# A change to a kernel

A Trainium2 kernel in raw Bass. Each change is traced through the code before it is run; then its result is given, and at the end why.

## The inputs

From the reference program:

~~~python
kernel_name = 'mk_adaln_d2_jaxref_r8_1b7aad'
~~~

The reference program's inputs, by name, type and shape:

~~~text
L0_attn_x: float32 [2, 1024, 128]
L0_attn_Wq: float32 [128, 128]
L0_attn_Wk: float32 [128, 128]
L0_attn_Wv: float32 [128, 128]
L0_ffn_cn_w1: float32 [128, 128]
L0_ffn_cn_b1: float32 [128]
L0_ffn_cn_w2: float32 [128, 64]
L0_ffn_cn_b2: float32 [64]
L0_ffn_cn_w3: float32 [64, 32]
L0_ffn_cn_b3: float32 [32]
L0_ffn_cn_w4: float32 [32, 1]
L0_ffn_cn_b4: float32 [1]
L0_ffn_gc_w1: float32 [128, 64]
L0_ffn_gc_b1: float32 [64]
L0_ffn_gc_w2: float32 [64, 32]
L0_ffn_gc_b2: float32 [32]
L0_ffn_gc_w3: float32 [32, 1]
L0_ffn_gc_b3: float32 [1]
L0_ffn_adaptive_range: float32 [1]
L0_c: float32 [2, 128]
L0_wmod: float32 [128, 768]
L1_attn_norm_w: float32 [2, 128]
L1_attn_in_proj_w: float32 [2, 512, 128]
L1_attn_conv_w: float32 [2, 256, 4]
L1_attn_conv_b: float32 [2, 256]
L1_attn_x_proj_w: float32 [2, 40, 256]
L1_attn_dt_w: float32 [2, 256, 8]
L1_attn_dt_b: float32 [2, 256]
L1_attn_A_log: float32 [2, 256, 16]
L1_attn_Dp: float32 [2, 256]
L1_attn_out_w: float32 [2, 128, 256]
L1_ffn_ln_gamma: float32 [128]
L1_ffn_ln_beta: float32 [128]
L1_ffn_router_w: float32 [128, 8]
L1_ffn_gate_up_w: float32 [8, 128, 1024]
L1_ffn_down_w: float32 [8, 512, 128]
L1_ffn_shared_gate_up_w: float32 [128, 256]
L1_ffn_shared_down_w: float32 [128, 128]
L1_c: float32 [2, 128]
L1_wmod: float32 [128, 768]
~~~

## The kernel

This version passes the check below. Parts that the changes do not touch are left out, as marked.

~~~python
from contextlib import ExitStack
import numpy as np
import concourse.bass as bass
from concourse import mybir
# ... lines 5 to 10 stand in the diff
P = 128
NB = 2
S = 1024
D = 128
TOK = NB * S
NT = TOK // P
TB = S // P
CH = 512
NC = TOK // CH
H, HD = 16, 8
BH = NB * H
DI, DS, DTR, KW = 256, 16, 8, 4
NBLK = DI // P
# ... lines 24 to 29 stand in the diff
NCK = 1 + (S - P) // STEP
assert P + (NCK - 1) * STEP == S
EPS = 1e-5
BETA = 0.6
CPL_COLS = ("cn_b1", "cn_b2", "cn_b3", "cn_w4", "cn_b4", "gc_b1", "gc_b2", "gc_w3", "gc_b3", "adaptive_range")
class Sig:
    def __init__(self, nc, ctx, name):
        self.sem = ctx.enter_context(nc.semaphore(name))
        self.n = 0
    def up(self, by=1):
        self.n += by
        return self.sem, by
    def at(self):
        return self.sem, self.n
class Ring:
    def __init__(self, nc, ctx):
        self.full = [ctx.enter_context(nc.semaphore(f"bank_full{k}")) for k in range(8)]
        self.free = [ctx.enter_context(nc.semaphore(f"bank_free{k}")) for k in range(8)]
        self.used = [0] * 8
        self.tiles, self.first, self.turn = [], 0, 0
    def bind(self, tiles, first=0):
        self.tiles, self.first, self.turn = tiles, first, 0
    def take(self):
        i = self.turn % len(self.tiles)
        self.turn += 1
        k = self.first + i
        use = self.used[k]
        self.used[k] += 1
        return Bank(self.tiles[i], (self.free[k], use), (self.full[k], use + 1), (self.free[k], use + 1))
class Bank:
    def __init__(self, ps, open_, full, left):
        self.ps, self.open, self.full, self.left = ps, open_, full, left
def wait_from(engine, sem, n):
    if n > 0:
        engine.wait_ge(sem, n)
def build(nc, A, out):
    ctx = ExitStack()
    with ctx:
        K = Kernel(nc, ctx, A, out)
# ... lines 69 to 74 left out
class Kernel:
    def __init__(self, nc, ctx, A, out):
        self.nc, self.ctx, self.A, self.out = nc, ctx, A, out
        self.pe, self.ve, self.ac, self.po, self.sp = nc.tensor, nc.vector, nc.scalar, nc.gpsimd, nc.sync
        self.ring = Ring(nc, ctx)
    def sb(self, scope, name, shape, dt=F32):
        return scope.enter_context(self.nc.sbuf_tensor(name, shape, dt))
    def banks(self, scope, name, n, first=0, wide=1):
        shape = [P, CH] if wide == 1 else [P, wide, CH]
        return [scope.enter_context(self.nc.psum_tensor(f"{name}{k}", shape, F32)) for k in range(n)]
    def sig(self, name):
        return Sig(self.nc, self.ctx, name)
# ... lines 87 to 93 left out
    def constants(self):
        A, ctx, pe, ve, ac, po, sp = self.A, self.ctx, self.pe, self.ve, self.ac, self.po, self.sp
        sb = lambda n, s, d=F32: self.sb(ctx, n, s, d)
        self.X = sb("x", [P, NT, D])
        self.HT = sb("h_t", [P, TOK])
        self.N = sb("normed", [P, NT, D])
        self.ident = sb("ident", [P, P])
        self.identb = sb("identb", [P, P], BF16)
        self.half = sb("minus_half", [P, NT])
# ... lines 103 to 111 left out
        self.mrow = [sb(f"mod_row{l}", [P, NB, 6, D]) for l in range(2)]
# ... lines 113 to 115 left out
        self.in_k = self.sig("in_ident")
        self.in_w = self.sig("in_weights")
# ... lines 118 to 121 left out
        self.ln_stats, self.ln_aggr, self.ln_eps, self.ln_root, self.normed = (
            self.sig(n) for n in ("ln_stats", "ln_aggr", "ln_eps", "ln_root", "normed"))
        self.mod_v, self.mod_g = self.sig("mod_vector"), self.sig("mod_gpsimd")
        for l in range(2):
            ac.dma_start(self.cT[l][:], A[f"cT{l}"]).then_inc(*self.in_c[l].up(16))
            ac.dma_start(self.wmod[l][:], A[f"L{l}_wmod"]).then_inc(*self.in_c[l].up(16))
        for b in range(NB):
            sp.dma_start(self.X[:, b * TB:(b + 1) * TB, :],
                         A["L0_attn_x"][b].rearrange("(k p) d -> p k d", p=P)).then_inc(*self.in_x[b].up(16))
        sp.dma_start(self.ident[:], A["k_ident"]).then_inc(*self.in_k.up(16))
        po.memset(self.half[:], -0.5).then_inc(*self.const_set.up())
        self.half_set = self.const_set.at()
        ac.wait_ge(*self.in_k.at())
        ac.activation(self.identb[:], self.ident[:], ACT.Copy).then_inc(*self.identb_set.up())
    def ac_silu_c(self, l):
        self.ac.wait_ge(*self.in_c[l].at())
        self.ac.activation(self.sil[l][:], self.cT[l][:], ACT.Silu).then_inc(*self.silu_c.up())
    def pe_mod_cols(self, l):
        pe, bank = self.pe, self.ring.take()
# ... lines 141 to 149 left out
        ve, m, step = self.ve, self.mcol[l], self.col_step
# ... lines 151 to 171 left out
        pe, ve, ac = self.pe, self.ve, self.ac
# ... lines 173 to 193 left out
    def po_finish_rows(self, l, rows_in):
        po, step, n = self.po, self.gate_rows, NB * D
        row = lambda i: self.mrow[l][:, :, i, :]
# ... lines 197 to 204 left out
        po = self.po
# ... lines 206 to 211 left out
    def layer_norm(self, src, ready):
        ve = self.ve
        def ve_stats(b):
            for m in ready[b]:
                ve.wait_ge(*m)
            tiles = range(b * TB, (b + 1) * TB)
# ... lines 218 to 234 left out
    def turn(self, normed, scale, bias, extra=(), to=None):
        pe, ve, ac = self.pe, self.ve, self.ac
        def pe_turn(c, bank):
            wait_from(pe, *bank.open)
            for j in range(4):
                pe.wait_ge(*normed[4 * c + j])
                mm = pe.transpose(bank.ps[:, j * P:(j + 1) * P], self.N[:, 4 * c + j, :], self.ident[:])
            mm.then_inc(bank.full[0], 1)
        def ac_turn(c, bank, dst):
            for m in extra:
                ac.wait_ge(*m)
            ac.wait_ge(*bank.full)
            ac.activation(dst, bank.ps[:], ACT.Identity, scale=scale(c // 2),
                          bias=bias(c // 2) if bias else 0.0).then_inc(bank.left[0], 1)
        def ve_turn(c, bank, dst):
            for m in extra:
                ve.wait_ge(*m)
            ve.wait_ge(*bank.full)
            if bias:
                ve.tensor_scalar(dst, bank.ps[:], scale(c // 2), bias(c // 2), ALU.mult, ALU.add).then_inc(
                    bank.left[0], 1)
            else:
                ve.tensor_scalar(dst, bank.ps[:], scale(c // 2), None, ALU.mult).then_inc(bank.left[0], 1)
        done = []
        pe.wait_ge(*self.in_k.at())
        for c in range(NC):
            bank = self.ring.take()
            pe_turn(c, bank)
            (ac_turn, ve_turn)[c % 2](c, bank, to(c) if to else self.HT[:, c * CH:(c + 1) * CH])
            done.append(bank.left)
        return done
    PARTS = ((0, TB), (TB, 3 * TB // 2), (3 * TB // 2, NT))
    def add_gated(self, src, l, i, ready):
        ve, po = self.ve, self.po
        def gated(engine, step, lo, hi, marks):
            b, n = lo // TB, hi - lo
            for m in marks:
                engine.wait_ge(*m)
            row = self.mrow[l][:, b, i:i + 1, :].to_broadcast([P, n, D])
            engine.tensor_tensor(src[:, lo:hi, :], src[:, lo:hi, :], row, ALU.mult).then_inc(*step.up())
            engine.wait_ge(*step.at())
            engine.tensor_tensor(self.X[:, lo:hi, :], self.X[:, lo:hi, :], src[:, lo:hi, :], ALU.add).then_inc(
                *step.up())
            return step.at()
        done = []
        for k, (lo, hi) in enumerate(self.PARTS):
            done.append(gated(po, self.mod_g, lo, hi, ready[k]) if k == 2 else gated(ve, self.mod_v, lo, hi, ready[k]))
        return done
    def mod_rows(self, dst, src, l, shift, normed):
        ve, po = self.ve, self.po
        def shifted(engine, step, lo, hi):
            b, n = lo // TB, hi - lo
            row = lambda i: self.mrow[l][:, b, i:i + 1, :].to_broadcast([P, n, D])
# ... lines 288 to 294 left out
        for k, (lo, hi) in enumerate(self.PARTS):
            done.append(shifted(po, self.mod_g, lo, hi) if k == 2 else shifted(ve, self.mod_v, lo, hi))
        return done
    def attention(self):
        nc, A, pe, ve, ac, po, sp = self.nc, self.A, self.pe, self.ve, self.ac, self.po, self.sp
        with ExitStack() as scope:
# ... lines 301 to 343 left out
            SC = float(HD) ** -0.5
# ... lines 345 to 615 left out
        A, pe, ve, ac, sp = self.A, self.pe, self.ve, self.ac, self.sp
# ... lines 617 to 797 left out
    def mamba(self):
        nc, A, pe, ve, ac, po, sp = self.nc, self.A, self.pe, self.ve, self.ac, self.po, self.sp
        with ExitStack() as scope:
# ... lines 801 to 885 left out
            for l in range(NL):
                with ExitStack() as pre:
                    self.ring.bind(self.banks(pre, f"m{l}_ps", 4))
                    wide = [pre.enter_context(nc.psum_tensor(f"m{l}_wide{k}", [P, S], F32)) for k in range(2)]
# ... lines 890 to 900 left out
        ve, step = self.ve, self.tri_set
# ... lines 902 to 912 left out
        ve, ac = self.ve, self.ac
        N, ssq = self.N, self.stat[:, :, 0]
# ... lines 915 to 931 left out
    def mamba_inputs(self, l, wide, xm_ready, rms, in_w):
        pe, ve, ac, po, sp = self.pe, self.ve, self.ac, self.po, self.sp
        N, hp, xb, zs, delta, du, dr = self.N, self.hp, self.xb, self.zs, self.delta, self.du, self.dr
        iw, xw, cw, cb, dtw, nw, ring = self.iw, self.xw, self.cw, self.cb, self.dtw, self.nw, self.ring
# ... lines 936 to 942 left out
        normed = []
# ... lines 944 to 950 left out
        ht = self.turn(normed, lambda b: nw[:, l:l + 1], None, (in_w,),
                       to=lambda c: hp[:, chunk[c][0], KW - 1 + chunk[c][1]:KW - 1 + chunk[c][1] + CH])
# ... lines 953 to 958 left out
        conv, low, mids, read_low, dx = {}, {}, {}, {}, {}
# ... lines 960 to 1106 left out
        def pe_du_turn(b, c, n, bank):
# ... lines 1108 to 1110 left out
            for i in range(n):
                for blk in range(NBLK):
                    lo, to = (c + i) * STEP, i * DI + blk * P
# ... lines 1114 to 1169 left out
        def turn_time(b):
            bank = ring.take()
            pe_b_turn(b, bank)
            ready = [ve_b_turn(b, bank)]
# ... lines 1174 to 1178 left out
            banks = []
# ... lines 1180 to 1183 left out
        for c in range(NC):
# ... lines 1185 to 1187 left out
            summed = ve_taps(c, bank)
# ... lines 1189 to 1207 left out
        for engine in (pe, ac, po, ve, sp):
            for m in last:
                engine.wait_ge(*m)
    def mamba_out(self, l, last_y):
        pe, ve, ring = self.pe, self.ve, self.ring
        zs, ow = self.zs, self.ow
        def pe_out(c, bank):
# ... lines 1215 to 1217 left out
            for j in range(4):
                t = 4 * c + j
                b, off = t // TB, (t % TB) * P
# ... lines 1221 to 1236 left out
    def mamba_scan(self, l):
        nc, pe, ve, ac, po, sp = self.nc, self.pe, self.ve, self.ac, self.po, self.sp
        with ExitStack() as scope:
            vps = [scope.enter_context(nc.psum_tensor(f"v{l}_{k}", [P, S], F32)) for k in range(NBLK)]
            hps = scope.enter_context(nc.psum_tensor(f"h{l}", [P, S], F32))
            yps = scope.enter_context(nc.psum_tensor(f"y{l}", [P, S], F32))
# ... lines 1243 to 1252 left out
            def sp_c_row(b, n):
# ... lines 1254 to 1256 left out
                sp.dma_start(csb[g % 3][:], self.c_dram[l, b, n:n + 1, :].to_broadcast([P, S])).then_inc(
                    *c_in[g % 3].up(16))
            def ac_filter(b, n):
                g = state(b, n)
                wait_from(ac, vmm.sem, NBLK * (g - 2))
                for c in range(NCK):
                    lo = c * STEP + DS if c else 0
                    w = ac.activation(wf[g % 3][:, lo:c * STEP + P], tri[min(c, 1)][:], ACT.Copy,
                                      scale=self.bT[b][:, c, n:n + 1])
                w.then_inc(*wset.up())
            def ac_decay(b, n):
                for blk in range(NBLK):
                    u = NBLK * state(b, n) + blk
                    wait_from(ac, hs.sem, u - 3)
                    ac.activation(da[u % 4], delta[:, blk, b, :], ACT.Exp,
                                  scale=am[:, l, blk, n:n + 1]).then_inc(*decay.up())
# ... lines 1273 to 1278 left out
            def po_skip(b):
                wait_from(po, gated.sem, NBLK * (NB * l + b))
                po.tensor_scalar(yacc, xb[:, 1, b, :], self.dp[:, l, 1:2], None, ALU.mult).then_inc(*skip.up())
# ... lines 1282 to 1290 left out
            def ve_scan(b, n, blk):
# ... lines 1292 to 1296 left out
                ve.tensor_tensor_scan((hps[:], hh)[blk], da[u % 4], vps[blk][:], 0.0, ALU.mult, ALU.add).then_inc(*hs.up())
            def ve_output(b, n):
# ... lines 1299 to 1302 left out
                ve.tensor_tensor(yp[0], hps[:], csb[g % 3][:], ALU.mult).then_inc(*ys.up())
            def po_output(b, n):
# ... lines 1305 to 1308 left out
                po.tensor_tensor(yp[1], hh, csb[g % 3][:], ALU.mult).then_inc(*yg.up())
# ... lines 1310 to 1313 left out
                po.tensor_tensor(yacc, yacc, yp[1], ALU.add).then_inc(*added.up())
            def pe_sum(b, n):
                pe.wait_ge(ys.sem, state(b, n) + 1)
                for c in range(2):
                    mm = pe.matmul(yps[:, c * CH:(c + 1) * CH], self.ident[:], yp[0][:, c * CH:(c + 1) * CH],
                                   start=False, stop=(n == DS - 1), skip_group_check=True)
                mm.then_inc(*ysum.up())
            def ve_gate(b, blk):
                ve.wait_ge((ysum, added)[blk].sem, state(b, DS - 1) + 1)
                y = (yps[:], yacc)[blk]
                ve.tensor_tensor(zs[:, blk, b, :], zs[:, blk, b, :], y, ALU.mult).then_inc(*gated.up())
# ... lines 1325 to 1334 left out
            for g, (b, n) in enumerate(states):
# ... lines 1336 to 1354 left out
                if g + 1 < len(states):
                    pe_momentum(*states[g + 1], 1)
            for blk in range(NBLK):
                y_ready[NB - 1] = ve_gate(NB - 1, blk)
            return y_ready
    def experts(self):
        nc, A, pe, ve, ac, po, sp = self.nc, self.A, self.pe, self.ve, self.ac, self.po, self.sp
        with ExitStack() as scope:
            sb = lambda n, s, d=F32: self.sb(scope, n, s, d)
            in_w = self.in_w
            gam, bet = sb("ln_gamma", [P, 1]), sb("ln_beta", [P, 1])
            rw, iota = sb("router_w", [P, E]), sb("iota", [P, E])
            sgu, sdn = sb("shared_gate_up", [P, 2 * P]), sb("shared_down", [P, D])
# ... lines 1368 to 1573 stand in the diff
        for b in range(NB):
            for m in marks[b]:
                sp.wait_ge(*m)
            sp.dma_start(self.out[b].rearrange("(k p) d -> p k d", p=P),
                         self.X[:, b * TB:(b + 1) * TB, :]).then_inc(*stored.up(16))
        sp.wait_ge(*stored.at())
def _layout(inputs):
    f = {k: np.ascontiguousarray(v) for k, v in inputs.items()}
    a = {"L0_attn_x": f["L0_attn_x"]}
    for l in range(2):
        a[f"cT{l}"] = f[f"L{l}_c"].T
        a[f"L{l}_wmod"] = f[f"L{l}_wmod"]
    for n in "qkv":
# ... lines 1587 to 1603 left out
    a["out_wT"] = m["out_w"].transpose(2, 0, 1).reshape(NBLK, P, NL, D).transpose(1, 0, 2, 3)
# ... lines 1605 to 1607 left out
    a["gate_up_w"] = f["L1_ffn_gate_up_w"]
    a["down_w"] = f["L1_ffn_down_w"].reshape(E, FB, P, D).transpose(0, 2, 1, 3)
# ... lines 1610 to 1615 left out
    for to, frm, sign in ((0, 2, 1.0), (1, 3, -1.0), (2, 0, -1.0), (3, 1, 1.0)):
# ... lines 1617 to 1619 left out
    a["k_iota"] = np.tile(np.arange(E, dtype=np.float32), (P, 1))
# ... lines 1621 to 1632 left out
~~~

## The check

Each version is built for the chip and then run in the instruction-level simulator with its race detector on. The run must end, and the outputs must be finite and agree with the reference within bounds. A version can fail by a data race, a semaphore race, a deadlock, NaN or inf, wrong values, a read of memory that it has not written, or a refusal by the build. The simulator fills memory that was never written with NaN and refuses most reads of bytes that still belong to an earlier tile.

## Change 1, to the kernel above

~~~diff
--- before.py
+++ after.py
@@ -5,6 +5,7 @@
 F32 = mybir.dt.float32
 BF16 = mybir.dt.bfloat16
 U32 = mybir.dt.uint32
+I32 = mybir.dt.int32
 ALU = mybir.AluOpType
 ACT = mybir.ActivationFunctionType
 AX_X = mybir.AxisListType.X
@@ -24,6 +25,7 @@
 NL = 2
 E, FF = 8, 512
 FB = FF // P
+NTILE = (2 * TOK + E * (P - 1)) // P
 R2 = 2 * DS
 LOW = slice(3 * R2, 3 * R2 + DTR)
 STEP = P - DS
@@ -1368,206 +1370,414 @@
             for t, n in ((gam, "ln_gamma"), (bet, "ln_beta"), (rw, "router_w"), (iota, "k_iota"),
                          (sgu, "shared_gate_up_w"), (sdn, "shared_down_w")):
                 ac.dma_start(t[:], A[n]).then_inc(*in_w.up(16))
-            gu = [sb(f"gate_up{s}", [P, 2 * FF]) for s in range(2)]
-            dn = [sb(f"down{s}", [P, FB, D]) for s in range(2)]
+            gu_all = sb("gate_up_all", [P, E * 2 * FF])
+            dn_all = sb("down_all", [P, E * FF])
+            gu = [sb(f"gate_up{s}", [P, 2 * FF]) for s in range(3)]
+            dn = [sb(f"down{s}", [P, FF]) for s in range(3)]
             hm = sb("moe_in", [P, NT, D])
-            acc = sb("moe_out", [P, NT, D])
+            acc = sb("moe_shared", [P, NT, D])
             lg = sb("logits", [P, NT, E])
             top = sb("top_values", [P, NT, 8])
             idx = sb("top_index", [P, NT, 8], U32)
             idf = sb("top_index_f", [P, NT, 8])
-            comb = sb("combine", [P, E, NT])
-            e2, w1, w2 = sb("exp_second", [P, NT]), sb("weight1", [P, NT]), sb("weight2", [P, NT])
+            e2, wt = sb("exp_second", [P, NT]), sb("weights", [P, 2 * NT])
             mk = [sb(f"mask{i}", [P, NT, E]) for i in range(2)]
-            gc = [sb(f"gate{i}", [P, CH]) for i in range(2)]
-            sg = [sb(f"silu_gate{i}", [P, CH]) for i in range(2)]
-            act = [sb(f"hidden{i}", [P, FB, CH]) for i in range(2)]
-            got = [self.sig(f"expert_in{s}") for s in range(2)]
-            gu_mm, clip, gate, hid, dn_mm, summed = (
-                self.sig(n) for n in ("gate_up_mm", "clipped", "gate_silu", "hidden", "down_mm", "summed"))
-            sh_gate, top_step, exp2 = (self.sig(n) for n in ("shared_silu", "top_step", "exp_second_done"))
-            def sp_fetch(e, s):
-                wait_from(sp, dn_mm.sem, NC * (e - 1))
-                sp.dma_start(gu[s][:], A["gate_up_w"][e:e + 1].rearrange("a d f -> (a d) f")).then_inc(*got[s].up(16))
-                sp.dma_start(dn[s][:], A["down_w"][e:e + 1].rearrange("a p k d -> (a p) k d")).then_inc(*got[s].up(16))
-            sp_fetch(0, 0)
+            both, off = sb("mask_both", [P, NT, E]), sb("offset", [P, E, NT])
+            tot, inc, first = (sb(n, [P, E, NT]) for n in ("tile_count", "count_to", "not_first"))
+            more, nte, end, base = sb("more_tiles", [P, E, NT]), *(sb(n, [P, E]) for n in ("tiles", "tile_end", "tile_base"))
+            slot, sloti, pos = sb("slot", [P, 2 * NT]), sb("slot_i", [P, 2 * NT], I32), sb("slot_pos", [P, 2 * NT])
+            ones, before = sb("ones", [P, P]), sb("before", [P, P])
+            at_p, at_t = sb("at_pos", [P, P]), sb("at_tile", [P, NTILE])
+            code, trash = sb("code", [P, 2 * NT]), sb("trash_row", [P, NTILE])
+            A1, B1 = sb("one_hot_pos", [P, 2 * NT, P]), sb("one_hot_tile", [P, 2 * NT, 2, NTILE])
+            past, eid = sb("past", [P, NTILE, E]), sb("expert_of", [P, NTILE], I32)
+            eidf, low, high = (sb(n, [P, NTILE]) for n in ("expert_of_f", "row_low", "row_high"))
+            src, dst = sb("row_from", [P, NTILE], U32), sb("row_to", [P, NTILE], U32)
+            ws = sb("slot_weight", [P, NTILE])
+            got = A1[:].rearrange("p (i t) d -> p i t d", i=2)
+            shg, shu = hm[:].rearrange("p t d -> p (t d)"), sb("shared_up", [P, TOK])[:]
+            xg = [sb(f"tile_rows{s}", [P, D]) for s in range(3)]
+            xt = [sb(f"tile_t{s}", [P, P]) for s in range(2)]
+            gc = [sb(f"gate{s}", [P, CH]) for s in range(2)]
+            sg = [sb(f"silu_gate{s}", [P, CH]) for s in range(2)]
+            hd = [sb(f"hidden{s}", [P, CH]) for s in range(2)]
+            yo = [sb(f"tile_out{s}", [P, D]) for s in range(3)]
+            n_dram = nc.dram_tensor("moe_normed", (TOK, D), F32, kind="Internal").ap()
+            y_dram = nc.dram_tensor("moe_out_rows", (2 * TOK + NTILE * P, D), F32, kind="Internal").ap()
+            (w_in, n_put, fixed, route, exp2, sh_step, weigh, x_mm, x_out, w_copy, d_copy, up_mm, clip, gate, hid, dn_mm,
+             y_out, y_in, mixed) = (self.sig(n) for n in (
+                "experts_in", "normed_put", "route_const", "route", "exp_second_done", "shared_step", "weigh", "x_mm", "x_out",
+                "gate_up_copy", "down_copy", "gate_up_mm", "clipped", "gate_silu", "hidden", "down_mm", "y_out", "y_in",
+                "mixed"))
+            x_in = [self.sig(f"x_in{s}") for s in range(3)]
+            y_put = [self.sig(f"y_put{s}") for s in range(3)]
+            for e in range(E):
+                sp.dma_start(gu_all[:, e * 2 * FF:(e + 1) * 2 * FF],
+                             A["gate_up_w"][e:e + 1].rearrange("a d f -> (a d) f")).then_inc(*w_in.up(16))
+                sp.dma_start(dn_all[:, e * FF:(e + 1) * FF].rearrange("p (k d) -> p k d", k=FB),
+                             A["down_w"][e:e + 1].rearrange("a p k d -> (a p) k d")).then_inc(*w_in.up(16))
+            def po_constants():
+                po.iota(at_p[:], [[1, P]], base=0, channel_multiplier=0, allow_small_or_imprecise_dtypes=True).then_inc(
+                    *fixed.up())
+                po.iota(at_t[:], [[P, NTILE]], base=0, channel_multiplier=0, allow_small_or_imprecise_dtypes=True).then_inc(
+                    *fixed.up())
+                po.iota(code[:], [[P, 2 * NT]], base=1, channel_multiplier=1, allow_small_or_imprecise_dtypes=True).then_inc(
+                    *fixed.up())
+                po.iota(trash[:], [[P, NTILE]], base=2 * TOK + 1, channel_multiplier=1,
+                        allow_small_or_imprecise_dtypes=True).then_inc(*fixed.up())
+                po.memset(ones[:], 1.0).then_inc(*fixed.up())
+                po.memset(first[:], 1.0).then_inc(*fixed.up())
+                po.wait_ge(*fixed.at())
+                po.memset(first[:, :, 0:1], 0.0).then_inc(*fixed.up())
+            def ve_constants():
+                ve.wait_ge(*fixed.at())
+                ve.wait_ge(*self.in_k.at())
+                ve.tensor_tensor_scan(before[:], ones[:], self.ident[:], 0.0, ALU.mult, ALU.add).then_inc(*route.up())
+                ve.wait_ge(*route.at())
+                ve.tensor_tensor(before[:], before[:], self.ident[:], ALU.subtract).then_inc(*route.up())
+                return route.at()
+            po_constants()
             normed = self.layer_norm(self.X, [self.x_parts[0:1], self.x_parts[1:3]])
             m = self.mod_rows(hm, self.N, 1, 3, normed)
             normed = self.layer_norm(hm, [m, m])
-            with ExitStack() as pre:
-                ring = self.ring
-                ring.bind(self.banks(pre, "moe_ps", 8))
-                ac.wait_ge(*in_w.at())
-                ht = self.turn(normed, lambda b: gam[:], lambda b: bet[:], (in_w.at(),))
-                pe.wait_ge(*in_w.at())
-                hidden, opened = [None] * NC, []
-                def pe_shared_up(c, half, bank):
+            for b in range(NB):
+                sp.wait_ge(*normed[(b + 1) * TB - 1])
+                sp.dma_start(n_dram[b * S:(b + 1) * S].rearrange("(k p) d -> p k d", p=P),
+                             self.N[:, b * TB:(b + 1) * TB, :]).then_inc(*n_put.up(16))
+            pre = scope.enter_context(ExitStack())
+            ring = self.ring
+            ring.bind(self.banks(pre, "moe_ps", 8))
+            ac.wait_ge(*in_w.at())
+            ht = self.turn(normed, lambda b: gam[:], lambda b: bet[:], (in_w.at(),))
+            pe.wait_ge(*in_w.at())
+            ruled = ve_constants()
+            def pe_logits(bank):
+                for c in range(NC):
                     pe.wait_ge(*ht[c])
-                    wait_from(pe, *bank.open)
-                    pe.matmul(bank.ps[:], sgu[:, half * P:(half + 1) * P], self.HT[:, c * CH:(c + 1) * CH],
-                              start=True, stop=True).then_inc(bank.full[0], 1)
-                def ve_shared_clip(c, bank):
-                    ve.wait_ge(*bank.full)
-                    if c > 1:
-                        ve.wait_ge(sh_gate.sem, c - 1)
-                    ve.tensor_scalar(gc[c % 2][:], bank.ps[:], -10.0, 10.0, ALU.max, ALU.min).then_inc(bank.left[0], 1)
-                def ac_shared_silu(c, bank):
-                    ac.wait_ge(*bank.left)
-                    if c > 1:
-                        ac.wait_ge(*hidden[c - 2])
-                    ac.activation(sg[c % 2][:], gc[c % 2][:], ACT.Silu).then_inc(*sh_gate.up())
-                def ve_shared_hidden(c, bank):
-                    ve.wait_ge(*bank.full)
-                    ve.wait_ge(*sh_gate.at())
-                    ve.tensor_tensor(act[0][:, c, :], sg[c % 2][:], bank.ps[:], ALU.mult).then_inc(bank.left[0], 1)
-                    hidden[c] = bank.left
-                def shared_up(c):
-                    g, u = ring.take(), ring.take()
-                    pe_shared_up(c, 0, g)
-                    pe_shared_up(c, 1, u)
-                    ve_shared_clip(c, g)
-                    ac_shared_silu(c, g)
-                    ve_shared_hidden(c, u)
-                def pe_logits(bank):
-                    for c in range(NC):
-                        pe.wait_ge(*ht[c])
-                    wait_from(pe, *bank.open)
-                    for t in range(NT):
-                        mm = pe.matmul(bank.ps[:, t * E:(t + 1) * E], self.HT[:, t * P:(t + 1) * P], rw[:],
-                                       start=True, stop=True)
-                    mm.then_inc(bank.full[0], 1)
-                def ve_logits(bank):
-                    ve.wait_ge(*bank.full)
-                    ve.tensor_copy(lg[:].rearrange("p t e -> p (t e)"), bank.ps[:, 0:NT * E]).then_inc(bank.left[0], 1)
-                def pe_shared_down(c, bank):
-                    pe.wait_ge(*hidden[c])
-                    wait_from(pe, *bank.open)
-                    for j in range(4):
-                        mm = pe.matmul(bank.ps[:, j * P:(j + 1) * P], act[0][:, c, j * P:(j + 1) * P], sdn[:],
-                                       start=True, stop=True)
-                    mm.then_inc(bank.full[0], 1)
-                def ac_shared_out(c, bank):
-                    ac.wait_ge(*bank.full)
-                    ac.activation(acc[:, 4 * c:4 * c + 4, :].rearrange("p k d -> p (k d)"), bank.ps[:],
-                                  ACT.Copy).then_inc(bank.left[0], 1)
-                    opened.append(bank.left)
-                def ve_top():
-                    for t in range(NT):
-                        ve.max(top[:, t, :], lg[:, t, :]).then_inc(*top_step.up())
-                    ve.wait_ge(*top_step.at())
-                    for t in range(NT):
-                        ve.max_index(idx[:, t, :], top[:, t, :], lg[:, t, :]).then_inc(*top_step.up())
-                    found = top_step.at()
-                    ve.tensor_tensor(e2[:], top[:, :, 1], top[:, :, 0], ALU.subtract).then_inc(*top_step.up())
-                    return found
-                def ac_second():
-                    ac.wait_ge(*top_step.at())
-                    ac.activation(e2[:], e2[:], ACT.Exp).then_inc(*exp2.up())
-                def ve_combine(found):
-                    ve.wait_ge(*found)
-                    ve.tensor_copy(idf[:].rearrange("p t e -> p (t e)"), idx[:].rearrange("p t e -> p (t e)")).then_inc(
-                        *top_step.up())
-                    ve.wait_ge(*exp2.at())
-                    ve.tensor_scalar(w2[:], e2[:], 1.0, None, ALU.add).then_inc(*top_step.up())
-                    ve.wait_ge(*top_step.at())
-                    ve.reciprocal(w1[:], w2[:]).then_inc(*top_step.up())
-                    ve.wait_ge(*top_step.at())
-                    ve.tensor_tensor(w2[:], e2[:], w1[:], ALU.mult).then_inc(*top_step.up())
-                    ve.wait_ge(*top_step.at())
-                    for i, w in ((0, w1), (1, w2)):
-                        ve.tensor_tensor(mk[i][:], idf[:, :, i:i + 1].to_broadcast([P, NT, E]),
-                                         iota[:][:, None, :].to_broadcast([P, NT, E]), ALU.is_equal).then_inc(
-                                             *top_step.up())
-                        ve.wait_ge(*top_step.at())
-                        ve.tensor_tensor(mk[i][:], mk[i][:], w[:][:, :, None].to_broadcast([P, NT, E]),
-                                         ALU.mult).then_inc(*top_step.up())
-                    ve.wait_ge(*top_step.at())
-                    ve.tensor_tensor(comb[:].rearrange("p e t -> p t e"), mk[0][:], mk[1][:], ALU.add).then_inc(
-                        *top_step.up())
-                shared_up(0)
-                shared_up(1)
-                bank = ring.take()
-                pe_logits(bank)
-                shared_up(2)
-                shared_up(3)
-                ve_logits(bank)
-                logits = bank.left
-                for c in range(NC):
+                wait_from(pe, *bank.open)
+                for t in range(NT):
+                    mm = pe.matmul(bank.ps[:, t * E:(t + 1) * E], self.HT[:, t * P:(t + 1) * P], rw[:],
+                                   start=True, stop=True)
+                mm.then_inc(bank.full[0], 1)
+            def ve_logits(bank):
+                ve.wait_ge(*bank.full)
+                ve.tensor_copy(lg[:].rearrange("p t e -> p (t e)"), bank.ps[:, 0:NT * E]).then_inc(bank.left[0], 1)
+            def ve_top(ready):
+                ve.wait_ge(*ready)
+                for t in range(NT):
+                    ve.max(top[:, t, :], lg[:, t, :]).then_inc(*route.up())
+                ve.wait_ge(*route.at())
+                for t in range(NT):
+                    ve.max_index(idx[:, t, :], top[:, t, :], lg[:, t, :]).then_inc(*route.up())
+                ve.tensor_tensor(e2[:], top[:, :, 1], top[:, :, 0], ALU.subtract).then_inc(*route.up())
+                self.second = route.at()
+                ve.wait_ge(*route.at())
+                ve.tensor_copy(idf[:].rearrange("p t e -> p (t e)"), idx[:].rearrange("p t e -> p (t e)")).then_inc(
+                    *route.up())
+                ve.wait_ge(*route.at())
+                for i in range(2):
+                    ve.tensor_tensor(mk[i][:], idf[:, :, i:i + 1].to_broadcast([P, NT, E]),
+                                     iota[:][:, None, :].to_broadcast([P, NT, E]), ALU.is_equal).then_inc(*route.up())
+                ve.wait_ge(*route.at())
+                ve.tensor_tensor(both[:], mk[0][:], mk[1][:], ALU.add).then_inc(*route.up())
+                return route.at()
+            def ac_second():
+                ac.wait_ge(*self.second)
+                ac.activation(e2[:], e2[:], ACT.Exp).then_inc(*exp2.up())
+            def ve_weights():
+                w1, w2 = wt[:, 0:NT], wt[:, NT:]
+                ve.wait_ge(*exp2.at())
+                ve.tensor_scalar(w2, e2[:], 1.0, None, ALU.add).then_inc(*weigh.up())
+                ve.wait_ge(*weigh.at())
+                ve.reciprocal(w1, w2).then_inc(*weigh.up())
+                ve.wait_ge(*weigh.at())
+                ve.tensor_tensor(w2, e2[:], w1, ALU.mult).then_inc(*weigh.up())
+            def pe_counts(masks, bank):
+                pe.wait_ge(*masks)
+                pe.wait_ge(*ruled)
+                wait_from(pe, *bank.open)
+                flat = both[:].rearrange("p t e -> p (t e)")
+                pe.matmul(bank.ps[:, 0:P], before[:], flat, start=True, stop=True)
+                pe.matmul(bank.ps[:, P:2 * P], ones[:], flat, start=True, stop=True).then_inc(bank.full[0], 1)
+            def ve_places(bank):
+                flat = lambda t: t[:].rearrange("p e t -> p (e t)")
+                ve.wait_ge(*bank.full)
+                ve.tensor_copy(tot[:].rearrange("p e t -> p t e"),
+                               bank.ps[:, P:2 * P].rearrange("p (t e) -> p t e", e=E)).then_inc(*route.up())
+                ve.wait_ge(*route.at())
+                ve.tensor_tensor_scan(flat(inc), flat(first), flat(tot), 0.0, ALU.mult, ALU.add).then_inc(*route.up())
+                ve.wait_ge(*route.at())
+                ve.tensor_tensor(more[:], inc[:, :, NT - 1:NT].to_broadcast([P, E, NT]),
+                                 at_t[:, None, 0:NT].to_broadcast([P, E, NT]), ALU.is_gt).then_inc(*route.up())
+                ve.tensor_tensor(off[:], inc[:], tot[:], ALU.subtract).then_inc(*route.up())
+                ve.wait_ge(*route.at())
+                ve.tensor_reduce(nte[:], more[:], AX_X, ALU.add).then_inc(*route.up())
+                ve.tensor_tensor(off[:], off[:], bank.ps[:, 0:P].rearrange("p (t e) -> p e t", e=E), ALU.add).then_inc(
+                    bank.left[0], 1)
+                ve.wait_ge(*route.at())
+                ve.tensor_tensor_scan(end[:], ones[:, 0:E], nte[:], 0.0, ALU.mult, ALU.add).then_inc(*route.up())
+                ve.wait_ge(*route.at())
+                ve.tensor_tensor(base[:], end[:], nte[:], ALU.subtract).then_inc(*route.up())
+                ve.wait_ge(*route.at())
+                ve.wait_ge(*bank.left)
+                ve.scalar_tensor_tensor(out=off[:], in0=base[:][:, :, None].to_broadcast([P, E, NT]), scalar=float(P),
+                                        in1=off[:], op0=ALU.mult, op1=ALU.add).then_inc(*route.up())
+                ve.wait_ge(*route.at())
+                for i in range(2):
+                    ve.tensor_tensor(mk[i][:], mk[i][:], off[:].rearrange("p e t -> p t e"), ALU.mult).then_inc(*route.up())
+                ve.wait_ge(*route.at())
+                for i in range(2):
+                    ve.tensor_reduce(slot[:, i * NT:(i + 1) * NT], mk[i][:], AX_X, ALU.add).then_inc(*route.up())
+                ve.wait_ge(*route.at())
+                ve.tensor_copy(sloti[:], slot[:]).then_inc(*route.up())
+                ve.wait_ge(*route.at())
+                ve.tensor_scalar(sloti[:], sloti[:], P - 1, None, ALU.bitwise_and).then_inc(*route.up())
+                ve.wait_ge(*route.at())
+                ve.tensor_copy(pos[:], sloti[:]).then_inc(*route.up())
+                ve.wait_ge(*route.at())
+                ve.tensor_tensor(slot[:], slot[:], pos[:], ALU.subtract).then_inc(*route.up())
+            def ve_one_hots():
+                both_k = lambda t, n: t[:, :, None].to_broadcast([P, 2 * NT, n])
+                ve.wait_ge(*route.at())
+                ve.wait_ge(*weigh.at())
+                ve.tensor_tensor(B1[:, :, 0, :], both_k(slot[:], NTILE), at_t[:, None, :].to_broadcast([P, 2 * NT, NTILE]),
+                                 ALU.is_equal).then_inc(*route.up())
+                ve.wait_ge(*route.at())
+                ve.tensor_tensor(B1[:, :, 1, :], B1[:, :, 0, :], both_k(wt[:], NTILE), ALU.mult).then_inc(*route.up())
+                ve.wait_ge(*route.at())
+                ve.tensor_tensor(B1[:, :, 0, :], B1[:, :, 0, :], both_k(code[:], NTILE), ALU.mult).then_inc(*route.up())
+                marks, n = [], 8
+                for q in range(0, 2 * NT, n):
+                    ve.tensor_tensor(A1[:, q:q + n, :], pos[:, q:q + n, None].to_broadcast([P, n, P]),
+                                     at_p[:, None, :].to_broadcast([P, n, P]), ALU.is_equal).then_inc(*route.up())
+                    marks += [route.at()] * n
+                return marks
+            def ve_expert_of():
+                ve.wait_ge(*route.at())
+                ve.tensor_scalar(end[:], end[:], float(P), None, ALU.mult).then_inc(*route.up())
+                ve.wait_ge(*route.at())
+                ve.tensor_tensor(past[:], at_t[:, :, None].to_broadcast([P, NTILE, E]),
+                                 end[:][:, None, :].to_broadcast([P, NTILE, E]), ALU.is_ge).then_inc(*route.up())
+                ve.wait_ge(*route.at())
+                ve.tensor_reduce(eidf[:], past[:], AX_X, ALU.add).then_inc(*route.up())
+                ve.wait_ge(*route.at())
+                ve.tensor_scalar(eid[:], eidf[:], float(E - 1), None, ALU.min).then_inc(*route.up())
+                return route.at()
+            def pe_slots(marks, bank):
+                wait_from(pe, *bank.open)
+                for i in range(2 * NT):
+                    pe.wait_ge(*marks[i])
+                    mm = pe.matmul(bank.ps[:, 0:2 * NTILE], A1[:, i, :], B1[:, i].rearrange("p a j -> p (a j)"),
+                                   start=(i == 0), stop=(i == 2 * NT - 1))
+                mm.then_inc(bank.full[0], 1)
+            def ve_rows(bank):
+                num = bank.ps[:, 0:NTILE]
+                ve.wait_ge(*bank.full)
+                ve.tensor_scalar(low[:], num, -1.0, 0.0, ALU.add, ALU.max).then_inc(*route.up())
+                ve.wait_ge(*route.at())
+                ve.tensor_scalar(high[:], low[:], float(TOK), float(TOK), ALU.is_ge, ALU.mult).then_inc(*route.up())
+                ve.wait_ge(*route.at())
+                ve.tensor_tensor(src[:], low[:], high[:], ALU.subtract).then_inc(*route.up())
+                rows_from = route.at()
+                ve.wait_ge(*route.at())
+                ve.scalar_tensor_tensor(out=high[:], in0=num, scalar=0.0, in1=trash[:], op0=ALU.is_equal,
+                                        op1=ALU.mult).then_inc(*route.up())
+                ve.tensor_copy(ws[:], bank.ps[:, NTILE:2 * NTILE]).then_inc(*route.up())
+                ve.wait_ge(*route.at())
+                ve.scalar_tensor_tensor(out=dst[:], in0=num, scalar=-1.0, in1=high[:], op0=ALU.add,
+                                        op1=ALU.add).then_inc(bank.left[0], 1)
+                return rows_from, bank.left
+            def pe_shared_up(c, half, bank):
+                wait_from(pe, *bank.open)
+                pe.matmul(bank.ps[:], sgu[:, half * P:(half + 1) * P], self.HT[:, c * CH:(c + 1) * CH],
+                          start=True, stop=True).then_inc(bank.full[0], 1)
+            def ac_shared_up(c, half, bank):
+                ac.wait_ge(*bank.full)
+                ac.activation((shg, shu)[half][:, c * CH:(c + 1) * CH], bank.ps[:], ACT.Copy).then_inc(bank.left[0], 1)
+            def shared_up(c):
+                for half in range(2):
                     bank = ring.take()
-                    pe_shared_down(c, bank)
-                    ac_shared_out(c, bank)
-                ve.wait_ge(*logits)
-                found = ve_top()
-                ac_second()
-                ve_combine(found)
-            for m in hidden + opened + [logits]:
-                pe.wait_ge(*m)
-                ac.wait_ge(*m)
-                ve.wait_ge(*m)
-            ve.wait_ge(*top_step.at())
-            gups = scope.enter_context(nc.psum_tensor("gate_up_ps", [P, 3, 2, CH], F32))
-            dps = scope.enter_context(nc.psum_tensor("down_ps", [P, 2, CH], F32))
-            def pe_up(u, e, c, f, kf, behind):
-                st, s = FB * u + f, e % 2
-                if c == 0 and f == 0:
-                    pe.wait_ge(got[s].sem, 32 * (e // 2 + 1))
-                wait_from(pe, hid.sem, st - behind)
-                for j in range(2):
-                    mm = pe.matmul(gups[:, kf, j, :], gu[s][:, j * FF + f * P:j * FF + (f + 1) * P],
-                                   self.HT[:, c * CH:(c + 1) * CH], start=True, stop=True)
-                mm.then_inc(*gu_mm.up())
-            def ve_clip(st, f, kf):
-                ve.wait_ge(gu_mm.sem, st + 1)
-                wait_from(ve, gate.sem, st - 1)
-                ve.tensor_scalar(gc[f % 2][:], gups[:, kf, 0, :], -10.0, 10.0, ALU.max, ALU.min).then_inc(*clip.up())
-            def ac_silu(st, f):
-                ac.wait_ge(clip.sem, st + 1)
-                wait_from(ac, hid.sem, st - 1)
-                ac.activation(sg[f % 2][:], gc[f % 2][:], ACT.Silu).then_inc(*gate.up())
-            def ve_hidden(u, c, f, kf):
-                ve.wait_ge(gate.sem, FB * u + f + 1)
-                wait_from(ve, dn_mm.sem, u - 1)
-                ve.tensor_tensor(act[c % 2][:, f, :], sg[f % 2][:], gups[:, kf, 1, :], ALU.mult).then_inc(*hid.up())
-            def pe_down(u, s, c):
-                pe.wait_ge(hid.sem, FB * (u + 1))
-                wait_from(pe, summed.sem, 4 * (u - 1))
-                for j in range(4):
-                    for f in range(FB):
-                        mm = pe.matmul(dps[:, c % 2, j * P:(j + 1) * P], act[c % 2][:, f, j * P:(j + 1) * P],
-                                       dn[s][:, f, :], start=(f == 0), stop=(f == FB - 1))
-                mm.then_inc(*dn_mm.up())
-            def ve_add_up(u, e, c):
-                ve.wait_ge(dn_mm.sem, u + 1)
+                    pe_shared_up(c, half, bank)
+                    ac_shared_up(c, half, bank)
+                return bank.left
+            def ve_shared_clip(ready):
+                ve.wait_ge(*ready)
+                ve.tensor_scalar(shg, shg, -10.0, 10.0, ALU.max, ALU.min).then_inc(*sh_step.up())
+            def ac_shared_silu():
+                ac.wait_ge(*sh_step.at())
+                ac.activation(shg, shg, ACT.Silu).then_inc(*sh_step.up())
+            def ve_shared_hidden():
+                ve.wait_ge(*sh_step.at())
+                ve.tensor_tensor(shu, shu, shg, ALU.mult).then_inc(*sh_step.up())
+            def pe_shared_down(c, bank):
+                pe.wait_ge(*sh_step.at())
+                wait_from(pe, *bank.open)
                 for j in range(4):
                     t = 4 * c + j
-                    wait_from(ve, summed.sem, 4 * u)
-                    ve.scalar_tensor_tensor(out=acc[:, t, :], in0=dps[:, c % 2, j * P:(j + 1) * P],
-                                            scalar=comb[:, e, t:t + 1], in1=acc[:, t, :], op0=ALU.mult,
-                                            op1=ALU.add).then_inc(*summed.up())
-            k, late = 0, None
-            for e in range(E):
-                for c in range(NC):
-                    u = NC * e + c
+                    mm = pe.matmul(bank.ps[:, j * P:(j + 1) * P], shu[:, t * P:(t + 1) * P], sdn[:], start=True, stop=True)
+                mm.then_inc(bank.full[0], 1)
+            def ac_shared_out(c, bank):
+                ac.wait_ge(*bank.full)
+                ac.activation(acc[:, 4 * c:4 * c + 4, :].rearrange("p k d -> p (k d)"), bank.ps[:],
+                              ACT.Copy).then_inc(bank.left[0], 1)
+                return bank.left
+            bank = ring.take()
+            pe_logits(bank)
+            ve_logits(bank)
+            masks = ve_top(bank.left)
+            ac_second()
+            shared_up(0)
+            shared_up(1)
+            bank = ring.take()
+            pe_counts(masks, bank)
+            ve_weights()
+            ve_places(bank)
+            counted = bank.left
+            shared_up(2)
+            shared_in = shared_up(3)
+            hot = ve_one_hots()
+            experts_known = ve_expert_of()
+            bank = ring.take()
+            pe_slots(hot, bank)
+            ve_shared_clip(shared_in)
+            rows_from, rows_to = ve_rows(bank)
+            ac_shared_silu()
+            ve_shared_hidden()
+            shared = []
+            for c in range(NC):
+                bank = ring.take()
+                pe_shared_down(c, bank)
+                shared.append(ac_shared_out(c, bank))
+            for mark in (*shared, counted, rows_to, shared_in):
+                pe.wait_ge(*mark)
+            pre.close()
+            xps = scope.enter_context(nc.psum_tensor("tile_t_ps", [P, 2, CH], F32))
+            gups = scope.enter_context(nc.psum_tensor("gate_up_ps", [P, 2, 2, CH], F32))
+            yps = scope.enter_context(nc.psum_tensor("down_ps", [P, 2, CH], F32))
+            def po_gather(j):
+                s = j % 3
+                wait_from(po, x_mm.sem, j - 2)
+                po.indirect_dma_start(xg[s][:], None, n_dram, bass.IndirectOffsetOnAxis(src[:, j:j + 1], 0)).then_inc(
+                    *x_in[s].up(16))
+            def pe_tile_turn(j):
+                pe.wait_ge(x_in[j % 3].sem, 16 * (j // 3 + 1))
+                wait_from(pe, x_out.sem, j - 1)
+                pe.transpose(xps[:, j % 2, 0:P], xg[j % 3][:], self.ident[:]).then_inc(*x_mm.up())
+            def ve_tile_turn(j):
+                ve.wait_ge(x_mm.sem, j + 1)
+                wait_from(ve, up_mm.sem, 2 * (j - 1))
+                ve.tensor_scalar(xt[j % 2][:], xps[:, j % 2, 0:P], gam[:], bet[:], ALU.mult, ALU.add).then_inc(*x_out.up())
+            def ac_weights(j):
+                e = ac.value_load(eid[0:1, j:j + 1], min_val=0, max_val=E - 1)
+                wait_from(ac, up_mm.sem, 2 * (j - 2))
+                ac.activation(gu[j % 3][:], gu_all[:, bass.ds(e * (2 * FF), 2 * FF)], ACT.Copy).then_inc(*w_copy.up())
+            def ve_weights_down(j):
+                e = ve.value_load(eid[0:1, j:j + 1], min_val=0, max_val=E - 1)
+                wait_from(ve, dn_mm.sem, j - 2)
+                ve.tensor_copy(dn[j % 3][:], dn_all[:, bass.ds(e * FF, FF)]).then_inc(*d_copy.up())
+            def pe_up(j):
+                pe.wait_ge(x_out.sem, j + 1)
+                pe.wait_ge(w_copy.sem, j + 1)
+                wait_from(pe, hid.sem, j - 1)
+                for half in range(2):
                     for f in range(FB):
-                        pe_up(u, e, c, f, k % 3, 2)
-                        ve_clip(FB * u + f, f, k % 3)
-                        ac_silu(FB * u + f, f)
-                        if late:
-                            ve_hidden(*late)
-                        late = (u, c, f, k % 3)
-                        if f == 1:
-                            if u:
-                                pe_down(u - 1, ((u - 1) // NC) % 2, (c - 1) % NC)
-                                ve_add_up(u - 1, (u - 1) // NC, (c - 1) % NC)
-                            if c == 0 and e + 1 < E:
-                                sp_fetch(e + 1, (e + 1) % 2)
-                        k += 1
-            ve_hidden(*late)
-            u = NC * E - 1
-            pe_down(u, 1, NC - 1)
-            ve_add_up(u, E - 1, NC - 1)
-            ready = [summed.at()]
-            self.x_parts = self.add_gated(acc, 1, 5, [ready, ready, ready])
+                        mm = pe.matmul(gups[:, j % 2, half, f * P:(f + 1) * P],
+                                       gu[j % 3][:, half * FF + f * P:half * FF + (f + 1) * P], xt[j % 2][:],
+                                       start=True, stop=True)
+                    mm.then_inc(*up_mm.up())
+            def ve_clip(j):
+                ve.wait_ge(up_mm.sem, 2 * j + 1)
+                wait_from(ve, gate.sem, j - 1)
+                ve.tensor_scalar(gc[j % 2][:], gups[:, j % 2, 0, :], -10.0, 10.0, ALU.max, ALU.min).then_inc(*clip.up())
+            def ac_silu(j):
+                ac.wait_ge(clip.sem, j + 1)
+                wait_from(ac, hid.sem, j - 1)
+                ac.activation(sg[j % 2][:], gc[j % 2][:], ACT.Silu).then_inc(*gate.up())
+            def ve_hidden(j):
+                ve.wait_ge(gate.sem, j + 1)
+                ve.wait_ge(up_mm.sem, 2 * j + 2)
+                wait_from(ve, dn_mm.sem, j - 1)
+                ve.tensor_tensor(hd[j % 2][:], sg[j % 2][:], gups[:, j % 2, 1, :], ALU.mult).then_inc(*hid.up())
+            def pe_down(j):
+                pe.wait_ge(hid.sem, j + 1)
+                pe.wait_ge(d_copy.sem, j + 1)
+                wait_from(pe, y_out.sem, j - 1)
+                for f in range(FB):
+                    mm = pe.matmul(yps[:, j % 2, 0:D], hd[j % 2][:, f * P:(f + 1) * P], dn[j % 3][:, f * D:(f + 1) * D],
+                                   start=(f == 0), stop=(f == FB - 1))
+                mm.then_inc(*dn_mm.up())
+            def ac_tile_out(j):
+                ac.wait_ge(dn_mm.sem, j + 1)
+                if j >= 3:
+                    ac.wait_ge(y_put[j % 3].sem, 16 * (j // 3))
+                ac.activation(yo[j % 3][:], yps[:, j % 2, 0:D], ACT.Copy, scale=ws[:, j:j + 1]).then_inc(*y_out.up())
+            def po_scatter(j):
+                s = j % 3
+                po.wait_ge(y_out.sem, j + 1)
+                po.indirect_dma_start(y_dram, bass.IndirectOffsetOnAxis(dst[:, j:j + 1], 0), yo[s][:], None).then_inc(
+                    *y_put[s].up(16))
+            def ve_add_shared(t):
+                row = self.mrow[1][:, t // TB, 5, :]
+                ve.tensor_tensor(acc[:, t, :], acc[:, t, :], row, ALU.mult).then_inc(*mixed.up())
+                ve.wait_ge(*mixed.at())
+                ve.tensor_tensor(self.X[:, t, :], self.X[:, t, :], acc[:, t, :], ALU.add).then_inc(*mixed.up())
+            for engine in (ac, ve):
+                engine.wait_ge(*experts_known)
+                engine.wait_ge(*w_in.at())
+            ac.wait_ge(*rows_to)
+            ve.wait_ge(*shared[-1])
+            po.wait_ge(*n_put.at())
+            po.wait_ge(*rows_from)
+            for j in range(3):
+                po_gather(j)
+                ac_weights(j)
+            po.wait_ge(*rows_to)
+            for j in range(2):
+                pe_tile_turn(j)
+                ve_tile_turn(j)
+                ve_weights_down(j)
+            pe_up(0)
+            ve_clip(0)
+            ac_silu(0)
+            ve_hidden(0)
+            for j in range(NTILE):
+                if j + 2 < NTILE:
+                    pe_tile_turn(j + 2)
+                    ve_tile_turn(j + 2)
+                if j + 3 < NTILE:
+                    ac_weights(j + 3)
+                if j + 1 < NTILE:
+                    pe_up(j + 1)
+                    ve_clip(j + 1)
+                    ac_silu(j + 1)
+                    ve_hidden(j + 1)
+                pe_down(j)
+                if j + 2 < NTILE:
+                    ve_weights_down(j + 2)
+                ac_tile_out(j)
+                if 4 <= j < 4 + NT:
+                    ve_add_shared(j - 4)
+                if j + 3 < NTILE:
+                    po_gather(j + 3)
+                po_scatter(j)
+            def sp_rows(b):
+                for i in range(2):
+                    lo = i * TOK + b * S
+                    sp.dma_start(got[:, i, b * TB:(b + 1) * TB, :],
+                                 y_dram[lo:lo + S].rearrange("(k p) d -> p k d", p=P)).then_inc(*y_in.up(16))
+            def add_rows(engine, lo, hi):
+                engine.wait_ge(*y_in.at())
+                engine.tensor_tensor(got[:, 0, lo:hi, :], got[:, 0, lo:hi, :], got[:, 1, lo:hi, :], ALU.add).then_inc(
+                    *mixed.up())
+                return [mixed.at()]
+            for s in range(3):
+                sp.wait_ge(*y_put[s].at())
+            for b in range(NB):
+                sp_rows(b)
+            ve.wait_ge(*mixed.at())
+            po.wait_ge(*mixed.at())
+            ready = [add_rows(po if k == 2 else ve, lo, hi) for k, (lo, hi) in enumerate(self.PARTS)]
+            self.x_parts = self.add_gated(got[:, 0], 1, 5, ready)
     def store(self):
         sp, stored = self.sp, self.sig("stored")
         marks = (self.x_parts[0:1], self.x_parts[1:3])
~~~

### Trace

1. Hunks in order.
 - Hunk 1 adds `I32`.
 - Hunk 2 adds `NTILE = (4096 + 8*127)//128 = 39`.
 - Hunk 3 replaces dense experts by routed tiles:
   - SBUF: `gu_all`, `dn_all`, rings of 3 for `gu`, `dn`, `xg`, `yo`, rings of 2 for `xt`, `gc`, `sg`, `hd`, routing tables, and `got` as a view of `A1`.
   - DRAM: `n_dram`, `y_dram`.
   - Semaphores: `fixed`, `route`, `weigh`, `sh_step`, `x_in[3]`, `y_put[3]`, `mixed`, `y_in` and others.
   - PSUM: 8 ring banks, then `xps` 2 + `gups` 4 + `yps` 2 = 8.
   - The tail: `sp_rows`, `add_rows`, `add_gated(got[:, 0], ...)`.

2. Space. `gu_all` is 32 KiB per partition, `dn_all` 16, `gu` 12, `dn` 6, `hm`, `acc` and `shared_up` 8 each, `A1` 16, `B1` 9.75, with roughly 28 for the rest. That makes about 144 KiB. The printed constants (`X`, `HT`, `N` 24 KiB, `mrow` 12 KiB) add 36. Several constants are left out, so no exact total can be formed. Nothing printed exceeds the usable 208 KiB.

3. Early writes. The `w_in` DMAs on sp and the iotas on po now write scope memory that the mamba phase held. Whether sp and po have waited for its readers depends on omitted lines; no fault is printed.

4. Constants. The six po instructions take `fixed` to 6, po waits 6, and `first[:, :, 0:1]` is set at 7. Vector waits 7. The scan gives `before[p,f]=1` for f>=p, and subtracting `ident` leaves f>p. As `lhsT` this yields the count over k<m, a strict rank.

5. Do routing numbers stay in range? Expert tile counts sum to at most 39. `more` compares the expert's total with 128·t for t<16, and a total is at most 2048, so 16 tiles suffice. `code` runs 1..4096. A filled slot gives `dst = code-1`. An empty slot gives `-1 + 4097 + p + 128j = 4096+p+128j`, at most 9087, and `y_dram` has 4096+4992=9088 rows. Empty slots read row 0 with weight 0. `eid` is capped at 7. Each real row is written once, so `sp_rows` reads no unwritten row.

6. Routing waits. In `ve_places`, `off` raises `bank.left` rather than `route`, and its next reader is preceded by `ve.wait_ge(*bank.left)`. `B1[...,0,:]` is overwritten by the code product only after a `route` wait covering the weight product. PE waits `marks[i]`, all later than that product's issue; is the code product itself complete? Its increment precedes each A1 increment on the one in-order Vector stream, and each mark counts it. The values close.

7. `sh_step` has two engines: Vector makes 1, ScalarE waits 1 and makes 2, Vector waits 2 and makes 3. Each increment follows a wait on the previous one, so they are chained.

8. Aliases. `shg` over `hm` is first written after `bank.full`, which follows PE waiting every `ht[c]`, themselves after every `normed`. `got` over `A1` is written after sp waits all `y_put` totals, which lie behind `rows_to` and hence the slot matmuls.

9. PSUM handover. Takes: turn 0-3, logits 4, up 5,6,7,0, counts 1, up 2,3,4,5, slots 6, down 7,0,1,2. PE waits the down banks' `left`, `counted`, `rows_to` and `shared_in` before `pre.close()`. Banks 3 and 4 were read by ScalarE before the read behind `shared_in`, and the Trainium skill's PSUM page calls ScalarE's queue strict FIFO. In the slots bank, 32 matmuls form one group with one start, so no second clear lands inside it. The two count matmuls each start and stop at once on disjoint columns.

10. Tile loop, j=0, 20, 38.
 - `po_gather(20)` waits `x_mm>=18`, so transpose 17 has read slot 2.
 - `ac_weights(20)` waits `up_mm>=36`, which is tile 17 done.
 - `ve_tile_turn(20)` waits 38, which is tile 18.
 - `pe_up(20)` waits `hid>=19`.
 - `ac_tile_out(20)` waits `y_put[2]>=96`: scatters 2,5,...,17 are six, 96.
 - At j=38 the guards skip tiles 39 and up.
 - For j=0 all subtracting waits drop out.
 - Order on PE is turn(j+2), up(j+1), down(j). Down needs `d_copy>=j+1`, issued two tiles ahead. ScalarE's weights(j+3) needs up(j), already queued. No cycle appears.
 - The `gups` halves are separate banks, so clipping one while PE fills the other does not collide.

11. Indirect scatters j and j+1 may be in flight together into `y_dram`. Their real indices are unique, trash rows included, and the DMA page of the Trainium skill asks for uniqueness within one DMA. No byte is shared. How the detector handles run-time addresses is not stated.

12. Operands. Vector instructions on PSUM carry one PSUM tensor each, `bitwise_and` is on I32, and GpSimd touches only SBUF. The number of registers for 39 `value_load` calls on each of two engines is not stated.

13. `mixed` in the loop: `ve_add_shared` makes two increments for each of 16 tiles, reaching 32, all from Vector. Both Vector and po then wait `mixed.at()`=32 before `add_rows`.

14. Are the next increments ordered? `add_rows(ve,0,8)` gives mark 33, `add_rows(ve,8,12)` mark 34, `add_rows(po,12,16)` mark 35. Each is preceded only by `engine.wait_ge(*y_in.at())`, 64. Vector and po thus start side by side, and neither waits on the other.

15. Consumers. `gated(ve, self.mod_v, 0, 8, [33])` waits `mixed>=33`, meant as "Vector's first add is done". If po's four-tile add finishes before Vector's eight-tile add, po's increment makes 33 and the wait passes. The multiply over `got[:, 0, 0:8]` is then not held for the add that wrote it. Mark 34 does not have the same flaw: Vector waits for it only after its wait on the first multiply's `mod_v` increment, and that multiply is issued after both Vector adds. Only po's wait for 35 needs all three.

16. Could a line close it? The waits on 32 order the earlier increments only. Queue order on Vector does not replace completion: the VectorE page of the Trainium skill reports that same-engine read-after-write without a semaphore can be stale. In `add_gated`, two engines use `mod_v` and `mod_g` separately; `mixed` has no such split. `y_in` is waited only at its total, so it is safe.

17. Weighing. The ambiguous wait on `mixed` at 33 exists on every schedule, since Vector's and po's increments are unordered. The early-write, register and scatter questions rest on unseen behaviour. The forecast is a semaphore race at the tail; possible stale data would be its consequence.

Verdict before the run: it fails with a semaphore race (chance of passing: 14 in 100).

### Result

The version failed with a semaphore race.

~~~text
SemaphoreRace: DVE (I-16277) waits for semaphore $223 mixed >= 33, which can be met by DVE (I-16271) (incremented it to 33) and also by Pool (I-16275) (incremented it to 35): on hardware the wait may pass after either.
~~~

## Trying a fix

Steps 14 and 15 found it: in `add_rows`, Vector's I-16271 makes `mixed` 33, while Pool's unordered I-16275, counted as 35, can also satisfy Vector's wait at 33. A repair needs one counter per engine; `mod_v` and `mod_g` already serve the consumer `add_gated` that way.

~~~diff
--- before.py
+++ after.py
@@ -1766,9 +1766,9 @@
                     sp.dma_start(got[:, i, b * TB:(b + 1) * TB, :],
                                  y_dram[lo:lo + S].rearrange("(k p) d -> p k d", p=P)).then_inc(*y_in.up(16))
-            def add_rows(engine, lo, hi):
+            def add_rows(engine, step, lo, hi):
                 engine.wait_ge(*y_in.at())
                 engine.tensor_tensor(got[:, 0, lo:hi, :], got[:, 0, lo:hi, :], got[:, 1, lo:hi, :], ALU.add).then_inc(
-                    *mixed.up())
-                return [mixed.at()]
+                    *step.up())
+                return [step.at()]
             for s in range(3):
                 sp.wait_ge(*y_put[s].at())
@@ -1777,5 +1777,6 @@
             ve.wait_ge(*mixed.at())
             po.wait_ge(*mixed.at())
-            ready = [add_rows(po if k == 2 else ve, lo, hi) for k, (lo, hi) in enumerate(self.PARTS)]
+            ready = [add_rows(po, self.mod_g, lo, hi) if k == 2 else add_rows(ve, self.mod_v, lo, hi)
+                     for k, (lo, hi) in enumerate(self.PARTS)]
             self.x_parts = self.add_gated(got[:, 0], 1, 5, ready)
     def store(self):
~~~

The two Vector adds raise only `mod_v` and the Pool add only `mod_g`, so each wait in `gated` is met by its own engine's adds. `mixed` ends at 32, all from Vector, and its waits for 32 still protect `X`. No semaphore or memory is added. The remaining risk is a fault hidden behind the first, such as an omitted use of the two counters. None is evident, so a pass is likely. Chance of passing: 86 in 100.

The patched version passed the check.

The pass confirms that the split removes the race and that the early loads and scatters into `y_dram` hid no second failure; the patched version was not run on a chip. It cures the fault without a new wait between Vector and Pool, so their adds may still overlap. It gives up nothing of the change. "A repair needs one counter per engine" is too strong: making Pool's add wait for both Vector adds would also order the increments, at the price of that overlap.

## Why change 1 failed

The rule is settled from the tools' source: with increments of 1, as here, and a wait that its engine does not already know to be met, an increment that the wait did not count is safe only when ordered after the wait or after the increments that the wait counted. Pool's was ordered after neither. Before the change all the marks that `experts` gave to `add_gated` were `summed.at()`, raised by Vector alone.

Damage on a chip is unclear and not run. The page cited in step 16 does not let the pipeline flush replace a wait, but it reports as measured that one intervening Vector instruction removes the staleness. Vector's second add is such an instruction.

The trace in hindsight. The forecast was right, and steps 13 to 15 decided it.

Steps 3 and 12 left doubts on omitted lines or unstated limits, and step 2 could form no total. The patched version keeps the early loads, the 39 `value_load` calls per engine, the allocations and the overlapping scatters of step 11, so build and simulator accept them; on a chip these are not run.

To carry over. When a change lets two engines, or two DMAs, increment one semaphore side by side, check each intermediate wait count against every order in which the increments can land; only a wait for the full total names all of them.
